# A change to a kernel

A Trainium2 kernel in Tile for eight cores. Each change is traced through the code before it is run; then its result is given, and at the end why.

## The inputs

From the reference program:

~~~python
kernel_name = 'mk_recurrent_d1_jaxref_r8_8102f9'
~~~

The reference program's inputs, by name, type and shape, before any split over the cores:

~~~text
L0_attn_x: bfloat16 [8, 1024, 128]
L0_attn_W_qk: bfloat16 [128, 1024]
L0_attn_b_qk: bfloat16 [1024]
L0_attn_W_v: bfloat16 [128, 512]
L0_attn_b_v: bfloat16 [512]
L0_attn_W_out: bfloat16 [512, 128]
L0_attn_b_out: bfloat16 [128]
L0_attn_ln_gamma: bfloat16 [128]
L0_attn_ln_beta: bfloat16 [128]
L0_ffn_Wg: bfloat16 [8, 128]
L0_ffn_W1: bfloat16 [8, 256, 128]
L0_ffn_b1: bfloat16 [8, 256]
L0_ffn_W2: bfloat16 [8, 256, 128]
L0_ffn_b2: bfloat16 [8, 256]
L0_ffn_W3: bfloat16 [8, 128, 256]
L0_ffn_b3: bfloat16 [8, 128]
~~~

## The kernel

This version passes the check below.

~~~python
from concourse import mybir
import concourse.bass as bass
BF = mybir.dt.bfloat16
F32 = mybir.dt.float32
U32 = mybir.dt.uint32
I32 = mybir.dt.int32
AF = mybir.ActivationFunctionType
ALU = mybir.AluOpType
AX = mybir.AxisListType
P = 128
NT = 8
H = 8
NE = 8
CAP = 384
NSLOT = NE * CAP
EPS = 1e-5
SHIFT = 40.0
RS2 = 2 ** -0.5
BURST = 26
def input_shard_spec():
    return {"L0_attn_x": (("core_a", "core_b", "hbm"), None, None)}
def kernel(tc, ins, outs):
    body(tc, ins, outs)
def body(tc, ins, outs):
    nc = tc.nc
    out = outs[0]
    x = ins["L0_attn_x"]
    V, A, G, T, SP = nc.vector, nc.scalar, nc.gpsimd, nc.tensor, nc.sync
    with tc.sbuf_pool(name="c", bufs=1) as c, tc.sbuf_pool(name="w", bufs=2) as w, \
            tc.tile_pool(name="dr", bufs=1, space=bass.MemoryType.DRAM) as dr, \
            tc.psum_pool(name="ps_s", bufs=2) as ps_s, tc.psum_pool(name="ps_o", bufs=2) as ps_o, \
            tc.psum_pool(name="ps_m", bufs=2) as ps_m:
        y_t = {}
        def mt(shape, dt, name):
            while len(lag) >= (1 if y_t else 2):
                lag.pop(0)()
            return ps_m.tile(shape, dt, name=name, tag="m")
        bad = c.tile([1, 1], I32, name="bad")
        region = tc.manual_schedule()
        region.__enter__()
        x_sb = c.tile([P, NT, P], BF, name="x_sb")
        xv = x[0, :, :].rearrange("(p t) d -> p t d", p=P)
        SP.dma_start(out=x_sb[:, 0:4, :], in_=xv[:, 0:4, :])
        SP.dma_start(out=x_sb[:, 4:8, :], in_=xv[:, 4:8, :])
        wqk = c.tile([P, 1024], BF, name="wqk")
        SP.dma_start(out=wqk[:], in_=ins["L0_attn_W_qk"][:, :])
        wg_n = c.tile([NE, P], BF, name="wg_n")
        SP.dma_start(out=wg_n[:], in_=ins["L0_ffn_Wg"][:, :])
        bqk = c.tile([4, 256], BF, name="bqk")
        SP.dma_start(out=bqk[:], in_=ins["L0_attn_b_qk"][:].rearrange("(c f) -> c f", c=4))
        wv = c.tile([P, 512], BF, name="wv")
        SP.dma_start(out=wv[:], in_=ins["L0_attn_W_v"][:, :])
        A.preload_act_table(AF.Sqrt)
        ident = c.tile([P, P], BF, name="ident")
        G.memset(ident[:], 0.0)
        G.affine_select(out=ident[:], in_=ident[:], pattern=[[-1, P]], compare_op=ALU.not_equal,
                        fill=1.0, base=0, channel_multiplier=1)
        zer = c.tile([P, 3 * P], BF, name="zer")
        V.memset(zer[:], 0.0)
        epst = c.tile([P, 1], F32, name="epst")
        V.memset(epst[:], EPS)
        xg_d = dr.tile([NSLOT, P], BF, name="xg_d")
        eo_d = dr.tile([NSLOT, P], BF, name="eo_d")
        SP.dma_start(out=xg_d[:, :].rearrange("(p a r) h -> p a (r h)", p=P, a=8),
                     in_=zer[:].unsqueeze(1).to_broadcast([P, 8, 3 * P]))
        w1T = c.tile([P, 1, 2048], BF, name="w1T")
        w2T = c.tile([P, 1, 2048], BF, name="w2T")
        w3T = c.tile([P, 2, 1024], BF, name="w3T")
        SP.dma_start_transpose(out=w1T[:], in_=ins["L0_ffn_W1"][:, :, :].rearrange("e f h -> (e f) h"))
        SP.dma_start_transpose(out=w2T[:], in_=ins["L0_ffn_W2"][:, :, :].rearrange("e f h -> (e f) h"))
        b1n = c.tile([NE, 256], BF, name="b1n")
        SP.dma_start(out=b1n[:], in_=ins["L0_ffn_b1"][:, :])
        b2n = c.tile([NE, 256], BF, name="b2n")
        SP.dma_start(out=b2n[:], in_=ins["L0_ffn_b2"][:, :])
        wo = c.tile([P, 4, P], BF, name="wo")
        SP.dma_start(out=wo[:], in_=ins["L0_attn_W_out"][:, :].rearrange("(c p) h -> p c h", p=P))
        SP.dma_start_transpose(out=w3T[:], in_=ins["L0_ffn_W3"][:, :, :].rearrange("e h f -> (e h) f"))
        bvn = c.tile([4, P], BF, name="bvn")
        SP.dma_start(out=bvn[:], in_=ins["L0_attn_b_v"][:].rearrange("(c f) -> c f", c=4))
        bo = c.tile([1, P], BF, name="bo")
        SP.dma_start(out=bo[:], in_=ins["L0_attn_b_out"][:].rearrange("(o h) -> o h", o=1))
        bet = c.tile([P, P], BF, name="bet")
        SP.dma_start(out=bet[:], in_=ins["L0_attn_ln_beta"][:].rearrange("(o h) -> o h", o=1).broadcast_to([P, P]))
        b3b = c.tile([P, NE * P], BF, name="b3b")
        SP.dma_start(out=b3b[:], in_=ins["L0_ffn_b3"][:, :].rearrange("(o e) h -> o (e h)", o=1).broadcast_to([P, NE * P]))
        gam = c.tile([P, P], BF, name="gam")
        SP.dma_start(out=gam[:], in_=ins["L0_attn_ln_gamma"][:].rearrange("(o h) -> o h", o=1).broadcast_to([P, P]))
        iotaE = c.tile([P, 2, NT, NE], U32, name="iotaE")
        G.iota(iotaE[:], pattern=[[0, 2 * NT], [1, NE]], base=0, channel_multiplier=0)
        eC = c.tile([P, NT, NE], F32, name="eC")
        G.iota(eC[:], pattern=[[0, NT], [CAP, NE]], base=0, channel_multiplier=0, allow_small_or_imprecise_dtypes=True)
        onesP = c.tile([P, P], BF, name="onesP")
        G.memset(onesP[:], 1.0)
        lst = c.tile([P, P], BF, name="lst")
        G.affine_select(out=lst[:], in_=onesP[:], pattern=[[1, P]], compare_op=ALU.is_gt,
                        fill=0.0, base=0, channel_multiplier=-1)
        st = c.tile([P, NT, 3], F32, name="st")
        rstd = c.tile([P, NT], F32, name="rstd")
        xn = c.tile([P, NT, P], BF, name="xn")
        xnT = c.tile([P, NT * P], BF, name="xnT")
        xT = c.tile([P, NT * P], BF, name="xT")
        def stats(pr):
            V.bn_stats(out=st[:, 2 * pr:2 * pr + 2, :].rearrange("p a b -> p (a b)"),
                       in_=x_sb[:, 2 * pr:2 * pr + 2, :].rearrange("p t d -> p d t"))
        sd = c.tile([P, NT], F32, name="sd")
        def sdev(hf):
            sl = slice(4 * hf, 4 * hf + 4)
            A.activation(out=sd[:, sl], in_=st[:, sl, 2], func=AF.Sqrt, bias=epst[:], scale=1.0 / P)
        def recip(hf):
            sl = slice(4 * hf, 4 * hf + 4)
            V.reciprocal(out=rstd[:, sl], in_=sd[:, sl])
        units_on = []
        def warm(n, cols=384):
            ps = ps_o.tile([P, 1, 512], F32, name="o", tag="o") if units_on else ps_s.tile([P, 2, 512], F32, name="s", tag="s")
            for _ in range(n):
                T.matmul(ps[:, 0, 0:cols], zer[:, 0:P], zer[:, 0:cols], start=True, stop=True)
        def norm_x(eng, t):
            eng.tensor_scalar(out=xn[:, t, :], in0=x_sb[:, t, :], scalar1=st[:, t, 1:2], scalar2=rstd[:, t:t + 1],
                              op0=ALU.subtract, op1=ALU.mult)
        lag = []
        hold = [False]
        def evict_later(f):
            if hold[0]:
                lag.append(f)
            else:
                f()
        def flush():
            while lag:
                lag.pop(0)()
        def trans(dst, srcs, name, pool=None):
            n = len(srcs)
            tp = mt([P, 512], BF, name) if pool is None else pool.tile([P, 2048], BF, name="s", tag="s")
            for i, s in enumerate(srcs):
                T.transpose(tp[:, i * P:(i + 1) * P], s, ident[:])
            evict_later(lambda: V.tensor_copy(out=dst, in_=tp[:, 0:n * P]))
        qT = [c.tile([P, 1024], BF, name=f"qT{i}") for i in range(4)]
        kT = [c.tile([P, 1024], BF, name=f"kT{i}") for i in range(4)]
        vA = c.tile([P, NT, H, 65], BF, name="vA")
        wqk_v = wqk[:].rearrange("p (c f j) -> p c f j", c=4, j=2)
        bqf = c.tile([P, 2, 4], F32, name="bqf")
        def proj(i, j, hf, eng="v"):
            ps = mt([P, 512], F32, "pj")
            T.matmul(ps[:], wqk_v[:, i, :, j], xnT[:, hf * 512:(hf + 1) * 512], start=True, stop=True)
            dst = (qT if j == 0 else kT)[i][:, hf * 512:(hf + 1) * 512]
            evict_later(lambda: V.tensor_scalar(out=dst, in0=ps[:], scalar1=bqf[:, j, i:i + 1], scalar2=None, op0=ALU.add))
        def proj_v(t):
            ps = mt([P, 512], F32, "pv_")
            T.matmul(ps[:], xnT[:, t * P:(t + 1) * P], wv[:], start=True, stop=True)
            evict_later(lambda: V.tensor_copy(out=vA[:, t, :, 0:64], in_=ps[:].rearrange("p (h d) -> p h d", h=H)))
        units = []
        blks = []
        for (i, t0, nt) in [(0, 0, 4), (0, 4, 4), (1, 0, 4), (1, 4, 4), (2, 0, 4), (3, 0, 4), (2, 4, 2), (3, 4, 2),
                            (2, 6, 2), (3, 6, 2)]:
            kpu = 4 // nt
            b = len(blks)
            blks.append((i, t0, nt, len(units), 8 // kpu))
            for u in range(8 // kpu):
                units.append((i, t0, nt, [u * kpu + k for k in range(kpu)], b, u))
        NU = len(units)
        s_tiles, p_tiles = {}, {}
        emitted = set()
        def S(u):
            emitted.add(u)
            i, t0, nt, kts, b, _ = units[u]
            Q = nt * P
            s = ps_s.tile([P, 2, 512], F32, name="s", tag="s")
            for k, kt in enumerate(kts):
                for a in range(2):
                    T.matmul(s[:, a, k * Q:(k + 1) * Q], kT[i][a * 64:(a + 1) * 64, kt * P:(kt + 1) * P],
                             qT[i][a * 64:(a + 1) * 64, t0 * P:(t0 + nt) * P], start=True, stop=True)
            s_tiles[u] = s
        def E(u):
            pt = w.tile([P, 2, 512], BF, name="pt", tag="pt", bufs=16)
            A.activation(out=pt[:], in_=s_tiles.pop(u)[:], func=AF.Exp, scale=0.125, bias=-SHIFT)
            p_tiles[u] = pt
        o_tiles = {}
        oT = [c.tile([P, 1024], BF, name=f"oT{i}") for i in range(4)]
        rcall = c.tile([P, 2, 4, NT], F32, name="rcall")
        def PV(*us):
            for a in range(2):
                for u in us:
                    i, t0, nt, kts, b, k0 = units[u]
                    Q = nt * P
                    one = nt <= 2
                    if b not in o_tiles:
                        o_tiles[b] = [ps_o.tile([P, 512], F32, name="o", tag="o") for _ in range(1 if one else 2)]
                    pt = p_tiles[u]
                    o = o_tiles[b][0 if one else a]
                    for k, kt in enumerate(kts):
                        for j in range(nt):
                            off = ((a * nt + j) if one else j) * 65
                            T.matmul(o[:, off:off + 65], pt[:, a, k * Q + j * P:k * Q + (j + 1) * P], vA[:, kt, 2 * i + a, :],
                                     start=(kt == 0 and j == 0 and (a == 0 or not one)), stop=(kt == NT - 1 and j == nt - 1 and (a == 1 or not one)))
            for u in us:
                p_tiles.pop(u)
        on_t = {}
        dma_blks = (0, 1, 2, 3)
        def onorm(b):
            for f in onorm_ops(b):
                f()
        def onorm_ops(b):
            ops = []
            i, t0, nt, _, _ = blks[b]
            on = w.tile([P, nt, 2, 64], BF, name="on", tag="on")
            ob = o_tiles.pop(b)
            na = 2 // len(ob)
            for n, o in enumerate(ob):
                ov = o[:, 0:na * nt * 65].rearrange("p (a j d) -> p a j d", a=na, j=nt)
                rc = rcall[:, n * na:(n + 1) * na, i, t0:t0 + nt]
                ops.append(lambda ov=ov, rc=rc: V.reciprocal(out=rc, in_=ov[:, :, :, 64]))
                ops.append(lambda n=n, ov=ov, rc=rc: V.tensor_tensor(
                    out=on[:, :, n * na:(n + 1) * na, :].rearrange("p j a d -> p a j d"), in0=ov[:, :, :, 0:64],
                    in1=rc.unsqueeze(3).to_broadcast([P, na, nt, 64]), op=ALU.mult))
            on_t[b] = on
            return ops
        def otrans(b, pool=None):
            i, t0, nt, _, _ = blks[b]
            on = on_t.pop(b)
            if b in dma_blks:
                for j in range(nt):
                    SP.dma_start_transpose(out=oT[i][:, (t0 + j) * P:(t0 + j + 1) * P].unsqueeze(1), in_=on[:, j, :, :].rearrange("p a d -> p (a d)"))
                return
            trans(oT[i][:, t0 * P:(t0 + nt) * P], [on[:, j, :, :].rearrange("p a d -> p (a d)") for j in range(nt)], "tpo", pool)
        wgT = c.tile([P, 2 * NE], BF, name="wgT")
        slot = c.tile([P, 2, NT], U32, name="slot")
        w12 = c.tile([P, 2, NT], F32, name="w12")
        gt = {}
        def g_wg(part):
            if part == 0:
                gt["sm"] = c.tile([NE, 1], F32, name="wgs")
                V.tensor_reduce(out=gt["sm"][:], in_=wg_n[:], op=ALU.add, axis=AX.X)
            elif part == 1:
                gt["nm"] = c.tile([NE, 1], F32, name="wgm")
                V.tensor_scalar(out=gt["nm"][:], in0=gt["sm"][:], scalar1=1.0 / P, scalar2=None, op0=ALU.mult)
            else:
                nm = gt["nm"]
                hl = c.tile([NE, 2, P], BF, name="wghl")
                V.tensor_scalar(out=hl[:, 0, :], in0=wg_n[:], scalar1=nm[:], scalar2=None, op0=ALU.subtract)
                V.scalar_tensor_tensor(out=hl[:, 1, :], in0=wg_n[:], scalar=nm[:], in1=hl[:, 0, :], op0=ALU.subtract, op1=ALU.subtract)
                gt["hl"] = hl
        def biasT():
            tp = mt([P, 512], BF, "tpg")
            bv = bqk[:].rearrange("c (f j) -> c f j", j=2)
            for j in range(2):
                T.transpose(tp[:, 4 * j:4 * j + 4], bv[:, :, j], ident[0:4, 0:4])
            V.tensor_copy(out=bqf[:], in_=tp[:, 0:8].rearrange("p (j c) -> p j c", j=2))
        def g_wgT():
            tp = mt([P, 512], BF, "tpg")
            for j in range(2):
                T.transpose(tp[:, 8 * j:8 + 8 * j], gt["hl"][:, j, :], ident[0:8, 0:8])
            V.tensor_copy(out=wgT[:], in_=tp[:, 0:16])
        def g_logits():
            lp = mt([P, NT, NE], F32, "lp")
            for t in range(NT):
                for j in range(2):
                    T.matmul(lp[:, t, :], xT[:, t * P:(t + 1) * P], wgT[:, j * NE:(j + 1) * NE], start=(j == 0), stop=(j == 1))
            lg = c.tile([P, NT, NE], F32, name="lg")
            V.tensor_copy(out=lg[:], in_=lp[:])
            gt["lg"] = lg
        def g_top():
            m8 = c.tile([P, NT, 8], F32, name="m8")
            for t in range(NT):
                V.max(out=m8[:, t, :], in_=gt["lg"][:, t, :])
            gt["m8"] = m8
        def g_idx():
            i8 = c.tile([P, NT, 8], U32, name="i8")
            gt["i8"] = i8
            for t in range(NT):
                V.max_index(out=i8[:, t, :], in_max=gt["m8"][:, t, :], in_values=gt["lg"][:, t, :])
        def g_mask():
            mk = c.tile([P, 2, NT, NE], BF, name="mk")
            V.tensor_tensor(out=mk[:], in0=iotaE[:], op=ALU.is_equal,
                            in1=gt["i8"][:, :, 0:2].rearrange("p t k -> p k t").unsqueeze(3).to_broadcast([P, 2, NT, NE]))
            gt["mk"] = mk
        def g_sum():
            mk = gt["mk"]
            M = c.tile([P, NT, NE], BF, name="M")
            V.tensor_tensor(out=M[:], in0=mk[:, 0, :, :], in1=mk[:, 1, :, :], op=ALU.add)
            gt["M"] = M
        def g_pos():
            M = gt["M"]
            pp = mt([P, NT, NE], F32, "pp")
            T.matmul(pp[:, :, :], lst[:], M[:, :, :], start=True, stop=False)
            for dd in range(1, NT):
                T.matmul(pp[:, dd:NT, :], onesP[:], M[:, 0:NT - dd, :], start=False, stop=(dd == NT - 1))
            posC = c.tile([P, NT, NE], F32, name="posC")
            V.tensor_tensor(out=posC[:], in0=pp[:], in1=eC[:], op=ALU.add)
            gt["posC"] = posC
        def g_slot1():
            ms = c.tile([P, 2, NT, NE], F32, name="ms")
            V.tensor_tensor(out=ms[:], in0=gt["posC"][:].unsqueeze(1).to_broadcast([P, 2, NT, NE]), in1=gt["mk"][:], op=ALU.mult)
            gt["ms"] = ms
        def g_slot2():
            slf = c.tile([P, 2, NT], F32, name="slf")
            V.tensor_reduce(out=slf[:], in_=gt["ms"][:], op=ALU.add, axis=AX.X)
            V.tensor_copy(out=slot[:], in_=slf[:])
        def pop1():
            if lag:
                lag.pop(0)()
        scat = []
        def g_scatter():
            for t in range(NT):
                for k in range(2):
                    ins_ = G.indirect_dma_start(out=xg_d[:, :], out_offset=bass.IndirectOffsetOnAxis(ap=slot[:, k, t:t + 1], axis=0),
                                                in_=xn[:, t, :], in_offset=None, oob_is_err=False)
                    if scat:
                        tc.declare_no_dep(ins_.ins, group="scat", reason="scatters write disjoint rows")
                    ins_ = ins_.ins
                    tc.add_to_no_dep_group("scat", ins_)
                    scat.append(ins_)
        gd = c.tile([P, NT], F32, name="gd")
        gw = c.tile([P, NT], F32, name="gw")
        def g_w1():
            V.tensor_tensor(out=gd[:], in0=gt["m8"][:, :, 0], in1=gt["m8"][:, :, 1], op=ALU.subtract)
            V.tensor_tensor(out=gd[:], in0=gd[:], in1=rstd[:], op=ALU.mult)
        def g_w2():
            A.activation(out=gw[:], in_=gd[:], func=AF.Tanh, scale=0.5)
        okt = c.tile([P, 2], F32, name="okt")
        def check_counts():
            pm = w.tile([P, NT, NE], F32, name="pm")
            mx = w.tile([P, 1], F32, name="pmx")
            V.tensor_tensor(out=pm[:], in0=gt["posC"][:], in1=eC[:], op=ALU.subtract)
            V.tensor_tensor(out=pm[:], in0=pm[:], in1=gt["M"][:], op=ALU.mult)
            V.tensor_reduce(out=mx[:], in_=pm[:].rearrange("p t e -> p (t e)"), op=ALU.max, axis=AX.X)
            V.tensor_scalar(out=okt[:, 0:1], in0=mx[:], scalar1=CAP - 0.5, scalar2=None, op0=ALU.is_lt)
        okr = c.tile([P, 8 * NT], F32, name="okr")
        def check_sums(part):
            rc = rcall[:].rearrange("p a i t -> p (a i t)")
            if part == 0:
                V.tensor_scalar(out=okr[:], in0=rc, scalar1=1e25, scalar2=okt[:, 0:1], op0=ALU.is_le, op1=ALU.mult)
            elif part == 1:
                V.scalar_tensor_tensor(out=okr[:], in0=rc, scalar=1e-30, in1=okr[:], op0=ALU.is_ge, op1=ALU.mult)
            else:
                V.tensor_reduce(out=gt["r", 6][:, 2 * P:2 * P + 1], in_=okr[:], op=ALU.min, axis=AX.X)
        def g_weights():
            for k in range(2):
                V.tensor_scalar(out=w12[:, k, :], in0=gw[:], scalar1=0.5 - k, scalar2=0.5, op0=ALU.mult, op1=ALU.add)
        bT = c.tile([P, 2, 2, NE], F32, name="bT")
        cst = c.tile([P, P], BF, name="cst")
        G.memset(cst[:], 0.0)
        xgT = c.tile([P, NE, CAP], BF, name="xgT")
        sg, hTs = {}, {}
        def consts():
            tp = mt([P, 512], BF, "tpc")
            for k, bn in enumerate((b1n, b2n)):
                bv = bn[:].rearrange("e (c f) -> e f c", c=2)
                for cc in range(2):
                    o = (k * 2 + cc) * 8
                    T.transpose(tp[:, o:o + 8], bv[:, :, cc], ident[0:8, 0:8])
            T.transpose(tp[:, 32:36], bvn[:], ident[0:4, 0:4])
            V.tensor_copy(out=bT[:].rearrange("p k c e -> p (k c e)"), in_=tp[:, 0:32])
            bvb = c.tile([P, 4], BF, name="bvb")
            V.tensor_copy(out=bvb[:], in_=tp[:, 32:36])
            gt["bvb"] = bvb
        def consts2():
            cp = mt([1, P], F32, "cp")
            for i in range(4):
                T.matmul(cp[:], gt["bvb"][:, i:i + 1], wo[:, i, :], start=(i == 0), stop=(i == 3))
            V.tensor_tensor(out=cst[0:1, :], in0=cp[:], in1=bo[:], op=ALU.add)
        def xload():
            for q in range(4):
                ld = SP.dma_start_transpose(out=xgT[:, 2 * q:2 * q + 2, :].rearrange("p a b -> p (a b)").unsqueeze(1),
                                            in_=xg_d[2 * q * CAP:(2 * q + 2) * CAP, :])
                for si in scat:
                    tc.add_manual_dep(ld.ins, si.name,
                                      mybir.DependencyInfo(mybir.DependencyClass.Sync, mybir.DependencyReason.DATA), reason="all scattered rows")
        def silu(e):
            g = ps_s.tile([P, 2, 512], F32, name="s", tag="s")
            sg[e] = w.tile([P, 2, CAP], BF, name="sg", tag="sg", bufs=8)
            for fc in range(2):
                T.matmul(g[:, fc, 0:CAP], w1T[:, 0, (2 * e + fc) * P:(2 * e + fc + 1) * P], xgT[:, e, :], start=True, stop=True)
            for fc in range(2):
                A.activation(out=sg[e][:, fc, :], in_=g[:, fc, 0:CAP], func=AF.Silu, bias=bT[:, 0, fc, e:e + 1], scale=1.0)
        def vhalf(e, fc):
            if fc == 0:
                hTs[e] = w.tile([P, 2, CAP], BF, name="hT", tag="hT", bufs=8)
            v = mt([P, CAP], F32, "v")[:]
            n = 2 * e + fc
            T.matmul(v, w2T[:, 0, n * P:(n + 1) * P], xgT[:, e, :], start=True, stop=True)
            V.scalar_tensor_tensor(out=hTs[e][:, fc, :], in0=v, scalar=bT[:, 1, fc, e:e + 1], in1=sg[e][:, fc, :], op0=ALU.add, op1=ALU.mult)
        def eout(e):
            flush()
            eo = mt([P, 3, P], F32, "eo")
            for j in range(3):
                for fc in range(2):
                    T.matmul(eo[:, j, :], hTs[e][:, fc, j * P:(j + 1) * P], w3T[:, fc, e * P:(e + 1) * P], start=(fc == 0), stop=(fc == 1))
            eos = w.tile([P, 3, P], BF, name="eos", tag="eos", bufs=3)
            V.tensor_tensor(out=eos[:], in0=eo[:], in1=b3b[:, e * P:(e + 1) * P].unsqueeze(1).to_broadcast([P, 3, P]), op=ALU.add)
            SP.dma_start(out=eo_d[e * CAP:(e + 1) * CAP, :].rearrange("(j p) h -> p j h", p=P), in_=eos[:])
        G2 = c.tile([P, NT, P], F32, name="G2")
        U2 = c.tile([P, NT, P], F32, name="U2")
        bx = c.tile([P, NT, P], F32, name="bx")
        eg = c.tile([P, NT, 2, P], BF, name="eg")
        mo = c.tile([P, NT, P], F32, name="mo")
        def gather():
            for t in range(NT):
                for k in range(2):
                    G.indirect_dma_start(out=eg[:, t, k, :], out_offset=None, in_=eo_d[:, :],
                                         in_offset=bass.IndirectOffsetOnAxis(ap=slot[:, k, t:t + 1], axis=0), oob_is_err=False)
        def comb_ops(t):
            return [lambda: V.tensor_scalar(out=mo[:, t, :], in0=eg[:, t, 0, :], scalar1=w12[:, 0, t:t + 1], scalar2=None, op0=ALU.mult),
                    lambda: V.scalar_tensor_tensor(out=mo[:, t, :], in0=eg[:, t, 1, :], scalar=w12[:, 1, t:t + 1], in1=mo[:, t, :],
                                                   op0=ALU.mult, op1=ALU.add)]
        def comb(t):
            for f in comb_ops(t):
                f()
        def weave(a, b):
            while a or b:
                if a:
                    a.pop(0)()
                if b:
                    b.pop(0)()
        gamc = c.tile([P, P], F32, name="gamc")
        gth = c.tile([P, NT, P], F32, name="gth")
        gz = c.tile([P, NT, P], F32, name="gz")
        def z0(t0, nt):
            sl = slice(t0, t0 + nt)
            A.activation(out=gth[:, sl, :], in_=mo[:, sl, :], func=AF.Tanh, scale=0.5)
        def z2(t0, nt):
            sl = slice(t0, t0 + nt)
            V.scalar_tensor_tensor(out=gz[:, sl, :], in0=gth[:, sl, :], scalar=1.0, in1=mo[:, sl, :], op0=ALU.add, op1=ALU.mult)
        def z3(t0, nt, eng):
            sl = slice(t0, t0 + nt)
            eng.tensor_tensor(out=U2[:, sl, :], in0=gz[:, sl, :], in1=bx[:, sl, :], op=ALU.mult)
        def z4(t0, nt, eng):
            sl = slice(t0, t0 + nt)
            eng.tensor_tensor(out=G2[:, sl, :], in0=gz[:, sl, :], in1=gamc[:].unsqueeze(1).to_broadcast([P, nt, P]), op=ALU.mult)
        def z5(t0, nt, eng):
            sl = slice(t0, t0 + nt)
            eng.tensor_tensor(out=U2[:, sl, :], in0=U2[:, sl, :], in1=x_sb[:, sl, :], op=ALU.add)
        def ymm(t0, nt, j, pairs=range(4)):
            if t0 not in y_t:
                y_t[t0] = mt([P, nt, P], F32, "y")
            y = y_t[t0]
            sl = slice((t0 + j) * P, (t0 + j + 1) * P)
            if 0 in pairs:
                T.matmul(y[:, j, :], onesP[:], cst[:], start=(j == 0), stop=False)
            for i in pairs:
                T.matmul(y[:, j, :], oT[i][:, sl], wo[:, i, :], start=False, stop=(i == 3 and j == nt - 1))
        def ostat(t0, nt):
            y = y_t[t0]
            if ("o", t0) not in gt:
                gt["o", t0] = (c.tile([P, nt, 3], F32, name=f"st2_{t0}"), c.tile([P, nt], F32, name=f"rs2_{t0}"))
            st2, rs2 = gt["o", t0]
            if nt == 1:
                s6 = c.tile([P, 6], F32, name=f"s6_{t0}")
                V.bn_stats(out=s6[:], in_=y[:, 0, :])
                V.bn_aggr(out=st2[:, 0, 1:3], in_=s6[:])
            else:
                for j in range(0, nt, 2):
                    V.bn_stats(out=st2[:, j:j + 2, :].rearrange("p a b -> p (a b)"), in_=y[:, j:j + 2, :].rearrange("p t d -> p d t"))
        def newton_ops(t0, nt, eng):
            st2, y = gt["o", t0]
            if ("nw", t0) not in gt:
                gt["nw", t0] = (c.tile([P, nt], F32, name=f"ve2_{t0}"), c.tile([P, nt], F32, name=f"nwa_{t0}"))
            v, a = gt["nw", t0]
            ops = [lambda: eng.tensor_scalar(out=v[:], in0=st2[:, :, 2], scalar1=1.0 / P, scalar2=EPS, op0=ALU.mult, op1=ALU.add),
                   lambda: eng.tensor_scalar(out=y[:].bitcast(I32), in0=v[:].bitcast(I32), scalar1=-0.5, scalar2=1597463007.0,
                                             op0=ALU.mult, op1=ALU.add)]
            for _ in range(2):
                ops += [lambda: eng.tensor_tensor(out=a[:], in0=y[:], in1=y[:], op=ALU.mult),
                        lambda: eng.scalar_tensor_tensor(out=a[:], in0=a[:], scalar=-0.5, in1=v[:], op0=ALU.mult, op1=ALU.mult),
                        lambda: eng.scalar_tensor_tensor(out=y[:], in0=a[:], scalar=1.5, in1=y[:], op0=ALU.add, op1=ALU.mult)]
            return ops
        def onewton(t0, nt, eng):
            weave(newton_ops(t0, nt, eng), [])
        def osqrt(t0):
            st2, rs2 = gt["o", t0]
            A.activation(out=rs2[:], in_=st2[:, :, 2], func=AF.Sqrt, bias=epst[:], scale=1.0 / P)
        def orecip(t0):
            rs2 = gt["o", t0][1]
            V.reciprocal(out=rs2[:], in_=rs2[:])
        tmps = {}
        SENDS = [0, 2, 4, 6]
        def make_res():
            for t0 in SENDS:
                pad = 2 if t0 == 6 else 0
                gt["r", t0] = c.tile([P, 2 * P + pad], BF, name=f"res{t0}")
                gt["e", t0] = c.tile([P, 8, 2 * P + pad], BF, name=f"every{t0}")
            G.memset(gt["r", 6][:, 2 * P:], 0.0)
        def otmp(t0, j):
            if (t0, j) not in tmps:
                tmps[t0, j] = tmp = w.tile([P, P], F32, name="tmp", tag="tmp", bufs=4)
                V.scalar_tensor_tensor(out=tmp[:], in0=y_t[t0][:, j, :], scalar=gt["o", t0][0][:, j, 1:2], in1=G2[:, t0 + j, :], op0=ALU.subtract, op1=ALU.mult)
        def ofin(t0, nt, j):
            st2, rs2 = gt["o", t0]
            res, col = gt["r", t0 + j - j % 2], (j % 2) * P
            otmp(t0, j)
            tmp = tmps.pop((t0, j))
            V.scalar_tensor_tensor(out=res[:, col:col + P], in0=tmp[:], scalar=rs2[:, j:j + 1], in1=U2[:, t0 + j, :], op0=ALU.mult, op1=ALU.add)
            if j == nt - 1:
                y_t.pop(t0)
        def collective():
            return tc.collective(replica_groups=[list(range(8))], shared_outs=[gt["e", t0][:] for t0 in SENDS], sems=len(SENDS))
        def osend(cc, t0):
            every, recv = gt["e", t0], cc.sems[t0 // 2]
            gt["inc", t0] = cc.remote_dma_broadcast_einops(every[:], gt["r", t0][:], remote_sem=recv, repeat="R p f -> S p R f")
        def oarrive(cc, t0):
            cc.wait_inc(cc.sems[t0 // 2], gt["inc", t0], acquire=[gt["e", t0][:]])
        def ostore(t0):
            SP.dma_start(out=out[:, :, :].rearrange("r (p t) h -> p r (t h)", p=P)[:, :, t0 * P:(t0 + 2) * P], in_=gt["e", t0][:, :, 0:2 * P])
        outblk = [(0, 4), (4, 2), (6, 2)]
        def slow():
            for t in range(NT):
                for i in range(4):
                    on = w.tile([P, 2, 64], BF, name="fon", tag="fon")
                    for a in range(2):
                        r = slice(a * 64, (a + 1) * 64)
                        s = ps_s.tile([P, 2, 512], F32, name="s", tag="s")
                        for k in range(2):
                            T.matmul(s[:, k, :], qT[i][r, t * P:(t + 1) * P], kT[i][r, k * 512:(k + 1) * 512], start=True, stop=True)
                        nb = w.tile([P, 1], F32, name="fnb", tag="fnb")
                        V.tensor_reduce(out=nb[:], in_=s[:].rearrange("p a b -> p (a b)"), op=ALU.max, axis=AX.X)
                        V.tensor_scalar(out=nb[:], in0=nb[:], scalar1=-0.125, scalar2=None, op0=ALU.mult)
                        pe = w.tile([P, 2, 512], BF, name="pt", tag="pt", bufs=16)
                        A.activation(out=pe[:], in_=s[:], func=AF.Exp, scale=0.125, bias=nb[:])
                        tp = ps_o.tile([P, 1024], BF, name="o", tag="o")
                        for k in range(NT):
                            T.transpose(tp[:, k * P:(k + 1) * P], pe[:].rearrange("p a b -> p (a b)")[:, k * P:(k + 1) * P], ident[:])
                        pT = w.tile([P, 2, 512], BF, name="pt", tag="pt", bufs=16)
                        pv = pT[:].rearrange("p a b -> p (a b)")
                        V.tensor_copy(out=pv, in_=tp[:])
                        o = mt([P, 65], F32, "fo")
                        for k in range(NT):
                            T.matmul(o[:], pv[:, k * P:(k + 1) * P], vA[:, k, 2 * i + a, :], start=(k == 0), stop=(k == NT - 1))
                        rc = w.tile([P, 1], F32, name="frc", tag="frc")
                        V.reciprocal(out=rc[:], in_=o[:, 64:65])
                        V.tensor_scalar(out=on[:, a, :], in0=o[:, 0:64], scalar1=rc[:], scalar2=None, op0=ALU.mult)
                    tq = mt([P, 512], BF, "ftp")
                    T.transpose(tq[:, 0:P], on[:].rearrange("p a d -> p (a d)"), ident[:])
                    V.tensor_copy(out=oT[i][:, t * P:(t + 1) * P], in_=tq[:, 0:P])
            cb = gz[:].rearrange("p t h -> p (t h)")[:, 0:2 * NT * NE].rearrange("p (k t e) -> p k t e", k=2, t=NT)
            for k in range(2):
                V.tensor_tensor(out=cb[:, k, :, :], in0=gt["mk"][:, k, :, :], in1=w12[:, k, :].unsqueeze(2).to_broadcast([P, NT, NE]), op=ALU.mult)
            V.tensor_tensor(out=cb[:, 0, :, :], in0=cb[:, 0, :, :], in1=cb[:, 1, :, :], op=ALU.add)
            V.memset(mo[:], 0.0)
            for e in range(NE):
                for hf in range(2):
                    sl = slice(hf * 512, (hf + 1) * 512)
                    g = ps_s.tile([P, 2, 512], F32, name="s", tag="s")
                    ge = w.tile([P, 2, 512], BF, name="pt", tag="pt", bufs=16)
                    h = w.tile([P, 2, 512], BF, name="pt", tag="pt", bufs=16)
                    for fc in range(2):
                        n = slice((2 * e + fc) * P, (2 * e + fc + 1) * P)
                        T.matmul(g[:, fc, :], w1T[:, 0, n], xnT[:, sl], start=True, stop=True)
                        A.activation(out=ge[:, fc, :], in_=g[:, fc, :], func=AF.Silu, bias=bT[:, 0, fc, e:e + 1], scale=1.0)
                        v = mt([P, 512], F32, "fv")
                        T.matmul(v[:], w2T[:, 0, n], xnT[:, sl], start=True, stop=True)
                        V.scalar_tensor_tensor(out=h[:, fc, :], in0=v[:], scalar=bT[:, 1, fc, e:e + 1], in1=ge[:, fc, :], op0=ALU.add, op1=ALU.mult)
                    for j in range(4):
                        t = hf * 4 + j
                        eo = mt([P, P], F32, "feo")
                        for fc in range(2):
                            T.matmul(eo[:], h[:, fc, j * P:(j + 1) * P], w3T[:, fc, e * P:(e + 1) * P], start=(fc == 0), stop=(fc == 1))
                        tm = w.tile([P, P], F32, name="ftm", tag="ftm")
                        V.tensor_tensor(out=tm[:], in0=eo[:], in1=b3b[:, e * P:(e + 1) * P], op=ALU.add)
                        V.scalar_tensor_tensor(out=mo[:, t, :], in0=tm[:], scalar=cb[:, 0, t, e:e + 1], in1=mo[:, t, :], op0=ALU.mult, op1=ALU.add)
            z0(0, NT)
            z2(0, NT)
            for z in (z3, z4, z5):
                z(0, NT, V)
            for (t0, nt) in outblk:
                for j in range(nt):
                    ymm(t0, nt, j)
                ostat(t0, nt)
                onewton(t0, nt, V)
                for j in range(nt):
                    ofin(t0, nt, j)
            with collective() as cc:
                for t0 in SENDS:
                    osend(cc, t0)
                for t0 in SENDS:
                    oarrive(cc, t0)
            for t0 in SENDS:
                ostore(t0)
        def fast():
            xs = [x_sb[:, t, :] for t in range(NT)]
            xns = [xn[:, t, :] for t in range(NT)]
            warm(6)
            raw = [ps_o.tile([P, 1024], BF, name="o", tag="o") for _ in range(2)]
            for t in range(4):
                T.transpose(raw[0][:, t * P:(t + 1) * P], xs[t], ident[:])
            stats(0)
            stats(1)
            sdev(0)
            A.activation(out=xT[:, 0:512], in_=raw[0][:, 0:512], func=AF.Copy)
            warm(3, 256)
            for t in range(4, 8):
                T.transpose(raw[1][:, (t - 4) * P:(t - 3) * P], xs[t], ident[:])
            warm(2, 256)
            stats(2)
            recip(0)
            stats(3)
            sdev(1)
            A.preload_act_table(AF.Exp)
            norm_x(G, 3)
            for t in range(3):
                norm_x(V, t)
            recip(1)
            norm_x(G, 7)
            norm_x(G, 6)
            tpn = mt([P, 512], BF, "tpn")
            for t in range(4):
                T.transpose(tpn[:, t * P:(t + 1) * P], xns[t], ident[:])
            V.tensor_copy(out=xnT[:, 0:512], in_=tpn[:])
            biasT()
            warm(4, 256)
            norm_x(V, 4)
            norm_x(V, 5)
            kq = [ps_s.tile([P, 2, 512], F32, name="s", tag="s") for _ in range(2)]
            T.matmul(kq[0][:, 0, 0:P], wqk_v[:, 0, :, 1], xnT[:, 0:P], start=True, stop=True)
            q0 = mt([P, 512], F32, "pj")
            T.matmul(q0[:, 0:256], wqk_v[:, 0, :, 0], xnT[:, 0:256], start=True, stop=True)
            T.matmul(kq[1][:, 0, 0:256], wqk_v[:, 0, :, 0], xnT[:, 256:512], start=True, stop=True)
            A.activation(out=kT[0][:, 0:P], in_=kq[0][:, 0, 0:P], func=AF.Identity, bias=bqf[:, 1, 0:1], scale=1.0)
            A.activation(out=qT[0][:, 256:512], in_=kq[1][:, 0, 0:256], func=AF.Identity, bias=bqf[:, 0, 0:1], scale=1.0)
            V.tensor_scalar(out=qT[0][:, 0:256], in0=q0[:, 0:256], scalar1=bqf[:, 0, 0:1], scalar2=None, op0=ALU.add)
            A.activation(out=xT[:, 512:1024], in_=raw[1][:, 0:512], func=AF.Copy)
            kr = mt([P, 384], F32, "pj")
            T.matmul(kr[:], wqk_v[:, 0, :, 1], xnT[:, P:512], start=True, stop=True)
            V.tensor_scalar(out=kT[0][:, P:512], in0=kr[:], scalar1=bqf[:, 1, 0:1], scalar2=None, op0=ALU.add)
            S(0)
            tpn = mt([P, 512], BF, "tpn")
            for t in range(4, 8):
                T.transpose(tpn[:, (t - 4) * P:(t - 3) * P], xns[t], ident[:])
            V.tensor_copy(out=xnT[:, 512:1024], in_=tpn[:])
            for part in range(3):
                g_wg(part)
            G.memset(vA[:, :, :, 64:65], 1.0)
            F = {}
            units_on.append(1)
            def at(u, *fs):
                F.setdefault(u, []).extend(fs)
            at(0, lambda: proj(0, 1, 1), lambda: S(2), g_wgT, lambda: warm(2, 256))
            at(1, g_logits, lambda: warm(3, 256))
            at(2, lambda: proj(0, 0, 1), g_top, g_idx)
            at(3, g_mask, lambda: proj_v(0), g_sum)
            at(4, g_pos, pop1, g_slot1, g_slot2, g_scatter)
            at(5, lambda: proj_v(1))
            for k in range(2, 8):
                at(4 + k, lambda k=k: proj_v(k))
            at(12, lambda: proj(1, 1, 0))
            at(13, lambda: proj(1, 0, 0))
            at(14, g_w1, consts)
            at(16, g_w2)
            at(17, lambda: proj(1, 1, 1))
            at(19, g_weights)
            at(20, xload)
            at(21, lambda: proj(1, 0, 1))
            def burst():
                vs = [(e, fc) for e in range(NE) for fc in range(2)]
                def some(n):
                    for _ in range(n):
                        vhalf(*vs.pop(0))
                for e in range(NE):
                    silu(e)
                    if e == NE - 1:
                        S(BURST + 1)
                    some([0, 2, 2, 1, 2, 2, 1, 2][e])
                S(BURST + 2)
                for u in (22, 23):
                    PV(u)
                    some(1)
                return [lambda: (some(1), eout(0)), lambda: (some(1), eout(1))] + [lambda e=e: eout(e) for e in range(2, NE)]
            at(23, lambda: proj(2, 1, 0))
            at(25, lambda: proj(2, 0, 0))
            at(22, lambda: proj(2, 1, 1))
            at(36, lambda: proj(3, 1, 0))
            at(37, lambda: proj(3, 0, 0))
            at(15, consts2)
            at(41, lambda: proj(3, 1, 1))
            at(43, lambda: proj(2, 0, 1))
            at(44, lambda: proj(3, 0, 1))
            at(19, check_counts)
            at(30, lambda: G.tensor_tensor(out=bx[:], in0=xn[:], in1=bet[:].unsqueeze(1).to_broadcast([P, NT, P]), op=ALU.add),
               lambda: G.tensor_scalar(out=bx[:], in0=bx[:], scalar1=0.5 * RS2, scalar2=None, op0=ALU.mult),
               lambda: G.tensor_scalar(out=gamc[:], in0=gam[:], scalar1=0.5 * RS2, scalar2=None, op0=ALU.mult))
            at(35, gather)
            for t in range(4):
                at(43 + t, lambda t=t: comb(t))
            at(49, lambda: comb(4))
            at(50, lambda: comb(5))
            at(48, lambda: z0(0, 4))
            at(49, lambda: z2(0, 4))
            at(50, lambda: [f(0, 4, G) for f in (z3, z5)])
            at(52, lambda: ostat(0, 4), lambda: weave(newton_ops(0, 4, V), onorm_ops(6) + [lambda: z4(0, 2, V), lambda: z4(2, 2, V)] + comb_ops(6) + comb_ops(7)))
            at(53, lambda: z0(4, 2))
            at(56, lambda: z0(6, 2))
            pvs = {}
            for b, (i, t0, nt, u0, n) in enumerate(blks):
                for k in range(n):
                    if b < 6:
                        s_ = [[6, 7, 8, 9, 10, 11, 12, 13], [16, 16, 17, 18, 18, 19, 20, 20],
                              [22, 22, 23, 24, 24, 25, BURST, BURST], [35, 35, 36, 36, 37, 37, 38, 38],
                              [40, 40, 41, 41, 42, 42, 43, 43], [45, 45, 46, 46, 47, 47, 48, 48]][b][k]
                    elif b == len(blks) - 1:
                        s_ = u0 + k + 1
                    else:
                        s_ = u0 + k + 1
                    s_ = max(s_, u0 + k + 1)
                    if s_ != BURST:
                        pvs.setdefault(s_, []).append(u0 + k)
                last = s_
                if b < len(blks) - 1:
                    at(last + (1 if b == 0 else 7 if b == 2 else 0), lambda b=b: b in (6, 7, 8) or onorm(b))
                    at(last + {1: 1, 2: 9, 3: 1, 7: 1, 8: 99}.get(b, 2), lambda b=b: otrans(b))
            for j in range(4):
                at(47 + j, lambda j=j: ymm(0, 4, j, range(3)))
                at(51, lambda j=j: ymm(0, 4, j, range(3, 4)))
            cx = []
            at(40, make_res)
            def enter():
                gt["cx"] = collective()
                cx.append(gt["cx"].__enter__())
            for j in (0, 2):
                at(53 + 3 * (j // 2), lambda j=j: [f(*g) for f, g in ((otmp, (0, j)), (otmp, (0, j + 1)), (ofin, (0, 4, j)), (ofin, (0, 4, j + 1)))])
            at(53, enter)
            for j in range(2):
                at(63, lambda j=j: ymm(6, 2, j, range(2)))
            at(54, lambda: osend(cx[0], 0))
            at(56, lambda: osend(cx[0], 2))
            at(56, lambda: z2(4, 2), lambda: [f(4, 2, G) for f in (z3, z4, z5)])
            for pairs in (range(3), range(3, 4)):
                for j in range(2):
                    at(58, lambda j=j, pairs=pairs: ymm(4, 2, j, pairs))
            at(58, lambda: oarrive(cx[0], 0), lambda: ostore(0), lambda: oarrive(cx[0], 2), lambda: ostore(2))
            at(58, lambda: ostat(4, 2), lambda: z2(6, 2), lambda: [f(6, 2, G) for f in (z3, z4, z5)])
            at(60, lambda: weave(newton_ops(4, 2, V), [lambda: None] * 2 + onorm_ops(8)), lambda: otmp(4, 0), lambda: otmp(4, 1),
               lambda: ofin(4, 2, 0), lambda: ofin(4, 2, 1), lambda: osend(cx[0], 4))
            first = {b[3] + b[4]: [lambda n=n: onorm(n)] for n, b in enumerate(blks) if n == 7}
            first.update({u: [lambda u=u: S(u + 2)] for u in [58]})
            ahead = {u: [lambda u=u: S(u + 2)] for u in [*range(1, 10), *range(27, 35)]}
            seq = []
            for u in range(NU):
                if u + 1 < NU and u + 1 not in emitted and u != BURST:
                    S(u + 1)
                E(u)
                for f in ahead.get(u, []):
                    f()
                PV(*pvs.get(u, []))
                hold[0] = u < 58
                flush()
                for f in first.get(u, []) + F.get(u, []):
                    f()
                if u == BURST:
                    flush()
                    hold[0] = False
                    seq = burst()
                elif seq:
                    seq.pop(0)()
            A.preload_act_table(AF.Sqrt)
            PV(*pvs.get(NU, []))
            hold[0] = True
            otrans(8)
            onorm(len(blks) - 1)
            flush()
            check_sums(0)
            otrans(len(blks) - 1, ps_s)
            for j in range(2):
                ymm(6, 2, j, range(2, 3))
            flush()
            hold[0] = False
            check_sums(1)
            check_sums(2)
            for j in range(2):
                ymm(6, 2, j, range(3, 4))
            ostat(6, 2)
            osqrt(6)
            otmp(6, 0)
            otmp(6, 1)
            orecip(6)
            ofin(6, 2, 0)
            ofin(6, 2, 1)
            osend(cx[0], 6)
            oarrive(cx[0], 4)
            oarrive(cx[0], 6)
            gt["cx"].__exit__(None, None, None)
            ostore(4)
            ostore(6)
            okm = c.tile([P, 1], BF, name="okm")
            V.tensor_reduce(out=okm[:], in_=gt["e", 6][:, :, 2 * P], op=ALU.min, axis=AX.X)
            fp = mt([1, 1], F32, "fp")
            T.matmul(fp[:], okm[:], onesP[:, 0:1], start=True, stop=True)
            V.tensor_scalar(out=bad[:], in0=fp[:], scalar1=P - 0.5, scalar2=None, op0=ALU.is_lt)
        fast()
        region.__exit__(None, None, None)
        flag = nc.values_load(bad[0:1, 0:1], min_val=0, max_val=1)
        with tc.If(flag != 0):
            slow()
~~~

## The check

Each version is built for the chip and then run in the instruction-level simulator with its race detector on. The run must end, and the outputs must be finite and agree with the reference within bounds. A version can fail by a data race, a semaphore race, a deadlock, NaN or inf, wrong values, a read of memory that it has not written, or a refusal by the build. The simulator fills memory that was never written with NaN and refuses most reads of bytes that still belong to an earlier tile. Tile gives a tile its slot at its first write; tiles of one tag take their slots in the order in which the code first writes them, while other ready work may be reordered; a deadlock over slots is found when the kernel is built.

## Change 1, to the kernel above

~~~diff
--- before.py
+++ after.py
@@ -657,10 +657,14 @@
                     if e == NE - 1:
                         S(BURST + 1)
                     some([0, 2, 2, 1, 2, 2, 1, 2][e])
+                    if e == 0:
+                        onorm(2)
+                    if e in (3, 6):
+                        PV(24 if e == 3 else 25)
                 S(BURST + 2)
-                for u in (22, 23):
-                    PV(u)
-                    some(1)
+                some(1)
+                PV(26)
+                some(1)
                 return [lambda: (some(1), eout(0)), lambda: (some(1), eout(1))] + [lambda e=e: eout(e) for e in range(2, NE)]
             at(23, lambda: proj(2, 1, 0))
             at(25, lambda: proj(2, 0, 0))
@@ -691,19 +695,19 @@
                 for k in range(n):
                     if b < 6:
                         s_ = [[6, 7, 8, 9, 10, 11, 12, 13], [16, 16, 17, 18, 18, 19, 20, 20],
-                              [22, 22, 23, 24, 24, 25, BURST, BURST], [35, 35, 36, 36, 37, 37, 38, 38],
-                              [40, 40, 41, 41, 42, 42, 43, 43], [45, 45, 46, 46, 47, 47, 48, 48]][b][k]
+                              [22, 22, 23, 24, 24, 25, 26, 26], [BURST, BURST, BURST, 30, 32, 34, 35, 36],
+                              [37, 38, 38, 39, 40, 40, 41, 41], [42, 43, 43, 44, 45, 46, 47, 48]][b][k]
                     elif b == len(blks) - 1:
                         s_ = u0 + k + 1
                     else:
                         s_ = u0 + k + 1
                     s_ = max(s_, u0 + k + 1)
-                    if s_ != BURST:
+                    if b != 3 or k > 2:
                         pvs.setdefault(s_, []).append(u0 + k)
                 last = s_
                 if b < len(blks) - 1:
-                    at(last + (1 if b == 0 else 7 if b == 2 else 0), lambda b=b: b in (6, 7, 8) or onorm(b))
-                    at(last + {1: 1, 2: 9, 3: 1, 7: 1, 8: 99}.get(b, 2), lambda b=b: otrans(b))
+                    at(last + (1 if b == 0 else 0), lambda b=b: b in (2, 6, 7, 8) or onorm(b))
+                    at(last + {1: 1, 2: 10, 3: 2, 7: 1, 8: 99}.get(b, 2), lambda b=b: otrans(b))
             for j in range(4):
                 at(47 + j, lambda j=j: ymm(0, 4, j, range(3)))
                 at(51, lambda j=j: ymm(0, 4, j, range(3, 4)))
@@ -729,7 +733,7 @@
                lambda: ofin(4, 2, 0), lambda: ofin(4, 2, 1), lambda: osend(cx[0], 4))
             first = {b[3] + b[4]: [lambda n=n: onorm(n)] for n, b in enumerate(blks) if n == 7}
             first.update({u: [lambda u=u: S(u + 2)] for u in [58]})
-            ahead = {u: [lambda u=u: S(u + 2)] for u in [*range(1, 10), *range(27, 35)]}
+            ahead = {u: [lambda u=u: S(u + 2)] for u in [*range(1, 16), *range(27, 37)]}
             seq = []
             for u in range(NU):
                 if u + 1 < NU and u + 1 not in emitted and u != BURST:
~~~

### Trace

**Step 1. The hunks in order.**
- Hunk 1, `burst()`: adds `onorm(2)` at e == 0, `PV(24)` after e == 3 and `PV(25)` after e == 6. `PV(22)` and `PV(23)` are replaced by `PV(26)`. Touched: ps_o tag "o" (2 buffers, one bank each), tags "on" and "pt".
- Hunk 2, PV table: new trips for blocks 3 to 5; the skip becomes `if b != 3 or k > 2`; onorm of block 2 leaves the trip lists; the otrans offsets of blocks 2 and 3 change.
- Hunk 3, `ahead`: ranges grow to u = 1..15 and u = 27..36. Touched: ps_s tag "s" (2 buffers of two banks), and the reads of `qT` and `kT` inside `S`.

**Step 2. Units and blocks.** With nt = 4, kpu = 1 and a block has 8 units; with nt = 2 it has 4. Block 0 is u0–7, block 1 is u8–15 (both i = 0), block 2 is u16–23 (i = 1, t0 = 0), block 3 is u24–31 (i = 1, t0 = 4), block 4 is u32–39 (i = 2), block 5 is u40–47 (i = 3), block 6 is u48–51, and so on to NU = 64.

**Step 3. Hunk 1: does every PV appear once, and after its E?**
Block 2 now has PV(16), PV(17) on trip 22, PV(18) on 23, PV(19), PV(20) on 24, PV(21) on 25, and PV(22), PV(23) on 26. In the loop `PV(*pvs.get(u, []))` precedes the `burst()` call, so block 2 is complete when `onorm(2)` runs at e == 0.
PV(24), PV(25) and PV(26) run inside burst, after E(24), E(25) and E(26). The skip removes exactly k = 0, 1, 2 of block 3 from the table. Every unit of the two blocks occurs once.

**Step 4. Hunk 1: ps_o slots.** Can block 3's accumulators open while block 2's two tiles are still held? Block 2 holds both "o" buffers until its last `onorm` read. `onorm(2)` is issued at e == 0, and PV(24), the first write of block 3's tiles, comes at e == 3. The readers of the old tiles are on VectorE ahead of everything that could depend on the new ones. That ordering closes the question.
The vhalf budget is 0+2+2+1+2+2+1+2 = 12, plus two `some(1)` calls, plus two in the returned lambdas, giving 16 = NE × 2. The list `vs` is emptied exactly.

**Step 5. Hunk 2: pt slots.** There are 16 buffers, so E(u) needs PV(u−16) earlier.
Block 3's remainder: PV(27) on trip 30, PV(28) on 32, PV(29) on 34, PV(30) on 35, PV(31) on 36. E(43) needs PV(27), E(47) needs PV(31): satisfied.
Block 4 runs PV(32) on 37 to PV(39) on 41; E(48) needs PV(32). Block 5 runs PV(40) on 42 to PV(47) on 48; E(56) needs PV(40). Live pt tiles never reach 16.

**Step 6. Hunk 2: the ps_o order and tag "on".** Block 3's last PV is on trip 36 and `onorm(3)` is in that trip's list; block 4 opens on trip 37. Block 4 ends on 41 with `onorm(4)` there; block 5 opens on 42. Block 2's `otrans` moves to 26 + 10 = 36 and is appended before `onorm(3)`. `on_t[2]` exists from the burst, and block 3's `otrans` is on 38. Two "on" buffers suffice.

**Step 7. Hunk 3: ps_s slots.** On a trip with `ahead`, S(u+2) is emitted after E(u), which frees u's tile; only u+1 is outstanding. For u = 10..15 nothing else in the trip lists takes tag "s": `warm` uses ps_o once `units_on` is set, and `silu` runs only in the burst. For u = 35, 36 the same holds. There is no slot cycle here.

**Step 8. Hunk 3: are the operands of the earlier S written?** For u = 35 and 36 the reads are S(37) and S(38): i = 2, kt = 5 and 6. `kT[2]` comes from the projections on trips 22 and 23, and `qT[2][:, 0:512]` from trip 25. All were flushed long before.
For u = 8..13 the new part, S(12)..S(15), reads `qT[0]` and `kT[0]`, whose last projections are on trips 0 and 2. Those reads close.

**Step 9. Hunk 3, u = 14: S(16).** `units[16]` is (1, 0, 4, [0]). It reads `kT[1][.., 0:128]` and `qT[1][a*64:(a+1)*64, 0:512]`. The writers are `at(12, lambda: proj(1, 1, 0))` for `kT[1]` and `at(13, lambda: proj(1, 0, 0))` for `qT[1]`.
Are those writes issued before trip 14's `ahead`? `proj` does not write at once: it ends in `evict_later(lambda: V.tensor_scalar(out=dst, ...))`, which appends to `lag` while `hold[0]` is true. The loop sets `hold[0] = u < 58`, so it is true on trips 12 and 13.

Walk by hand:
- Trip 12: the PV and flush, then `proj(1, 1, 0)`; lag = [kT[1] eviction].
- Trip 13: E(13), ahead S(15), PV(7), `flush()` issues the `kT[1]` eviction. Then `proj(1, 0, 0)` runs its matmul; lag = [qT[1] eviction].
- Trip 14: S(15) is already emitted; E(14); ahead issues S(16); `PV()` is empty; only then does `flush()` issue the `qT[1]` eviction.

**Step 10. Could anything empty `lag` between?** The `while len(lag) >= (1 if y_t else 2)` in `mt` needs two entries, as `y_t` is empty, and no further `mt` follows in trip 13. The list F[13] holds only this projection: the `proj_v` calls end on trip 11, `onorm(0)` is on 14, `otrans(0)` on 15. `pop1` occurs on trip 4 only. `first` has keys 56 and 58 only. So nothing drains it.

**Step 11. Is there an older write of those bytes?** `qT[1]` is allocated by `c.tile([P, 1024], BF, name=f"qT{i}")`, and no memset touches it. The direct projections in `fast()` write `qT[0]` and `kT[0]` only. The first write of `qT[1]` is precisely the delayed eviction. Before the change S(16) was emitted at the top of trip 15, after trip 14's flush.
Under `tc.manual_schedule()` the S(16) matmul therefore precedes the tile's first write in program order. Dependency tracking makes the later eviction a write after read and cannot supply the value. The tile has no slot at that read.

**Step 12. Remaining place.** On trip 15, S(17) comes after the flush of trip 14, so its `qT[1]` and `kT[1]` reads are covered. `kT[1]` half 1 (trip 17) is first needed by S(20), emitted on trip 19. Only S(16) is exposed.

**Step 13. Weighing.** One fault is found and it does not depend on scheduling: the matmul of S(16) takes `qT[1][:, 0:512]` before anything has written it. Had the simulator let it run, NaN would follow through Exp, but the unwritten read is met first. A refusal by the builder for a read of an unwritten tile is a weaker alternative. The forecast is failure by a read of memory never written.

Verdict before the run: it reads memory that it has not written, or goes out of bounds (chance of passing: 3 in 100).

### Result

The version read memory that it had not written, or went out of bounds.

~~~text
concourse.bass_interp.WorkerFailure: Worker process crashed during simulation: 1 (exit code 1), 2 (exit code 1), 3 (exit code 1), 4 (exit code 1), 5 (exit code 1), 6 (exit code 1), 7 (exit code 1), 8 (exit code 1)
Worker 1 raised RuntimeError: Attempt to read data for sbuf tensor qT1_175 (id: 37) accessed memory that's uninitialized
(The other workers' errors are in this exception's `raised`, and on stderr.)
~~~

## Trying a fix

Steps 9 to 11 found this fault: all eight workers stop, and worker 1 names `qT1_175` (id 37), the `qT[1]` that S(16) reads. Projecting `qT[1]` on trip 12 lets trip 13's flush supply it, keeping `range(1, 16)`, whereas dropping 14 would surrender the early score.

~~~diff
--- before.py
+++ after.py
@@ -640,6 +640,5 @@
             for k in range(2, 8):
                 at(4 + k, lambda k=k: proj_v(k))
-            at(12, lambda: proj(1, 1, 0))
-            at(13, lambda: proj(1, 0, 0))
+            at(12, lambda: proj(1, 1, 0), lambda: proj(1, 0, 0))
             at(14, g_w1, consts)
             at(16, g_w2)
~~~

Trip 12 leaves two evictions in `lag`, and trip 13's `flush()` issues both before trip 14's `ahead` emits S(16). The second `mt` finds one entry in `lag`, and the two projections fit the two "m" buffers, since `proj_v(7)` was evicted by trip 12's flush. S(17) needs the same halves. The remaining risk is a second fault hidden in the new PV, `onorm` or score order; the slot counts and operand writes recounted there hold. Chance of passing: 91 in 100.

The patched version passed the check.

The run confirms that projecting `qT[1]` on trip 12 cures the fault in the simulator; the patched version was not run on a chip. All of the change stays, the early `S(16)` and `S(17)` included. What it gives up is the spacing of two projections over two trips: both now queue on trip 12. Hunks 1 and 2 passed only together with the rest, so no run proves either alone.

## Why change 1 failed

The deciding rule comes from the code: a deferred eviction must be issued before any unit that reads it. Before the change `range(1, 10)`, ending at `S(11)`, protected these lines, by leaving `S(16)` to the top of trip 15.

A run on a chip would go wrong too (not run): TensorE would multiply whatever bytes lay there, and the later eviction cannot correct scores already computed.

The trace in hindsight. Step 9 decided it, with step 10 showing that nothing drains `lag` and step 11 that no older write exists.

Step 8 is false at "For u = 8..13 the new part": `S(12)` to `S(15)` come from u = 10..13, since `range(1, 10)` already covered 8 and 9.

The result settles step 13's doubt: the builder did not refuse, and the unwritten read came before any NaN. The patched version passing with all three hunks of the change in place agrees with steps 3 to 7.

To carry over. When a software-pipelined loop emits a unit one trip earlier, list that unit's operands and check that each deferred eviction is issued, not merely queued, before the new emission point; here that means comparing the place of `ahead` with that of `flush()` within the trip.
